# A change to a kernel

A Trainium2 kernel in raw Bass. Each change is traced through the code before it is run; then its result is given, and at the end why.

## The inputs

From the reference program:

~~~python
kernel_name = 'mk_macaron_d1_jaxref_r8_261d13'
~~~

The reference program's inputs, by name, type and shape:

~~~text
L0_attn_resid: float32 [4, 1024, 128]
L0_attn_W_Q: float32 [128, 16, 64]
L0_attn_W_K: float32 [128, 16, 64]
L0_attn_W_V: float32 [128, 16, 64]
L0_attn_W_out: float32 [64, 16, 128]
L0_attn_b_out: float32 [128]
L0_ffn_wqkv: float32 [2, 128, 1536]
L0_ffn_q_scale: float32 [2, 64]
L0_ffn_k_scale: float32 [2, 64]
L0_ffn_wo: float32 [2, 512, 128]
L0_ffn_ln_g: float32 [2, 128]
L0_ffn_ln_b: float32 [2, 128]
L0_ffn_w1: float32 [2, 128, 682]
L0_ffn_b1: float32 [2, 682]
L0_ffn_w2: float32 [2, 341, 128]
L0_ffn_b2: float32 [2, 128]
~~~

## The kernel

This version passes the check below. Parts that the changes do not touch are left out, as marked.

~~~python
from contextlib import ExitStack
import concourse.bass as bass
from concourse import mybir
F32 = mybir.dt.float32
BF16 = mybir.dt.bfloat16
F32R = mybir.dt.float32r
ACT = mybir.ActivationFunctionType
ALU = mybir.AluOpType
AX = mybir.AxisListType
P = 128
BANK = 512
GROUP = BANK // P
LN_EPS = 1e-5
NORM_FLOOR = 1e-24
MASKED = -1e30
def build_program(nc, x_in, wq_t, wk_t, wv, w_out, b_out, wqkv, qk_scale, wo, ln_g, ln_b,
                  w1, b1, w2, b2, rot_cos, rot_sin, local_mask, not_first, causal_mask, identity,
                  out):
    B, TOKENS, DIM = x_in.shape
    T = TOKENS // P
    DEPTH, _, INNER3 = wqkv.shape
    INNER = INNER3 // 3
    DH = qk_scale.shape[3]
    HEADS = INNER // DH
    PAIRS = HEADS // 2
    HID = w2.shape[1]
    HC = (HID + P - 1) // P
    HROWS = [min(P, HID - P * j) for j in range(HC)]
    NT = DEPTH * T
    W = P // 2
# ... lines 31 to 35 left out
    with ExitStack() as ctx:
        def sb(name, shape, dt=F32, at=ctx):
            return at.enter_context(nc.sbuf_tensor(name, shape, dt))
# ... lines 39 to 41 left out
        ident = sb("ident", [P, P])
# ... lines 43 to 47 left out
        wo_sb = sb("wo_sb", [P, DEPTH, PAIRS, P])
# ... lines 49 to 53 left out
        scale_row = sb("scale_row", [P, DEPTH, 2, DH])
        cos_t = sb("cos_t", [P, NT, 2, DH])
        sin_t = sb("sin_t", [P, NT, 2, DH])
        lmask = sb("lmask", [P, 3, P], BF16)
        cmask = sb("cmask", [P, 2, P], BF16)
# ... lines 59 to 64 stand in the diff
        mv = sb("mv", [P, B, 2])
        veps = sb("veps", [P, B])
        rstd = sb("rstd", [P, B])
        ln_st = sb("ln_st", [P, B, 6])
# ... lines 69 to 77 left out
        y = sb("y", [P, B, NT, P], at=local)
        h_hi = sb("h_hi", [P, 2, B, P + 4], F32R, at=local)
        h_lo = sb("h_lo", [P, 2, B, P + 4], F32R, at=local)
        sq = sb("sq", [P, 2, HEADS, DH], at=local)
        t1 = sb("t1", [P, 2, 2, HEADS, DH], at=local)
        t2 = sb("t2", [P, 2, HEADS, DH], at=local)
        ss = sb("ss", [P, 2 * HEADS], at=local)
# ... lines 85 to 87 left out
        v_cur = sb("v_cur", [P, B, INNER], at=local)
        v_mix = sb("v_mix", [P, B, INNER], at=local)
        probs = sb("probs", [P, HEADS, P], at=local)
        probs_t = sb("probs_t", [P, HEADS, P], at=local)
# ... lines 92 to 94 left out
        z_n = sb("z_n", [P, HEADS, DH], at=local)
# ... lines 96 to 122 left out
        def bank(name, n=1):
# ... lines 124 to 129 left out
        ps_z = bank("ps_z")
# ... lines 131 to 136 left out
        stack_done = sem("stack_done")
        names = """
            ln_stats ln_aggr ln_veps ln_rstd ln_out
            wqkv_hi wqkv_ready w1_hi w1_ready b1_folded b1_ready
# ... lines 141 to 147 stand in the diff
            m_made m_hi m_lo m_copied ca_stats ca_aggr ca_veps ca_rstd ca_xn ca_bias
            ca_turned ca_xn_hi ca_xn_lo ca_xn_t ca_proj ca_q_hi ca_q_ready ca_v_ready
            ca_s ca_max ca_exp ca_pt ca_pt_dve ca_pt_act ca_pv
            ca_inverted ca_rinv_ready ca_r_made ca_rt_ready ca_z_ready ca_o ca_x_added""".split()
        S = {n: sem(n) for n in names}
# ... lines 153 to 161 left out
        NU = NT * B
        SLOTS = NU + 9
        PARTS = ((0, 0), (0, 1), (1, 0))
        def slot(h):
            return GROUP * (h % 2) + h // 2
        def into(i):
            return (i + T) % NT
# ... lines 169 to 174 stand in the diff
            return 0 <= m < NT
        def pe_stack(pe, p):
            U, N = NU * p, NT * p
            def turn_in(i):
                if i < T:
                    pe.wait_ge(S["ln_out"], T * p + i + 1)
                else:
                    pe.wait_ge(S["y2_done"], N + i - T + 1)
                for b in range(B):
                    mm = pe.transpose(ps_w[:, P * b:P * b + P], y[:, b, i, :], ident[:])
                mm.then_inc(S["turned_in"], 1)
            def fold_bias():
                pe.wait_ge(const_loaded, CONSTS)
                for lay in range(DEPTH):
                    for c_ in range(2):
                        for j in range(HC):
                            at = (2 * lay + c_) * HC + j
                            cols = slice(HID * c_ + P * j, HID * c_ + P * j + HROWS[j])
                            mm = pe.matmul(ps_t[0:HROWS[j], at:at + 1], raw_w1(lay)[:, cols],
                                           b_col[:, lay:lay + 1], start=True, stop=True)
                mm.then_inc(S["b1_folded"], 1)
            for s in range(-1, SLOTS):
                i, k = divmod(s, B)
                lay = min(i, NT - 1) // T
                def project(dst, c_, b):
                    cols = slice(INNER * c_, INNER * c_ + INNER)
                    for n, (part_h, part_w) in enumerate(PARTS):
                        mm = pe.matmul(dst, (h_hi, h_lo)[part_h][:, i % 2, b, 0:P],
# ... lines 203 to 205 left out
                def project_qk():
                    if k == 0:
                        pe.wait_ge(S["h_ready"], N + i + 1)
                        if tile(i - 3):
                            pe.wait_ge(S["u_done"], HC * (N + i - 3) + 1)
# ... lines 211 to 216 left out
                def project_v():
                    wait(pe, S["v_ready"], U + s)
                    project(ps_v[:, :], 2, k).then_inc(S["v_made"], 1)
                def turn_banks_free():
                    if k == 1 and tile(i - 3):
                        pe.wait_ge(S["y2_done"], N + i - 3 + 1)
                    if k == 2 and tile(i - 2):
                        pe.wait_ge(S["hn_ready_t"], N + i - 2 + 1)
                    if k == 3 and tile(i + 1):
                        pe.wait_ge(S["h_ready"], N + i + 2)
                    if p == 0 and s == 4:
                        pe.wait_ge(S["b1_ready"], 1)
                    if k == 0 and tile(i):
                        pe.wait_ge(S["h_ready"], N + i + 1)
                    if k == 0 and tile(i - 3):
                        pe.wait_ge(S["u_done"], HC * (N + i - 3) + 2)
                def turn_qk(v):
                    pe.wait_ge(S["scaled"], U + v + 1)
                    for c_, dst, done in ((0, ps_t, "q_turned"), (1, ps_w, "k_turned")):
                        for j in range(PAIRS):
                            mm = pe.transpose(dst[:, P * j:P * j + P],
                                              t1[:, v % 2, c_, 2 * j:2 * j + 2, :], ident[:])
                        mm.then_inc(S[done], 1)
                def project_out(v):
                    pe.wait_ge(S["z_ready"], U + v + 1)
                    for j in range(PAIRS):
                        mm = pe.matmul(ps_z[:, 0:P], z_t[:, j, :], wo_sb[:, v // B // T, j, :],
                                       start=(j == 0), stop=(j == PAIRS - 1))
                    mm.then_inc(S["o_made"], 1)
                def scores(v):
# ... lines 247 to 253 left out
                    if k == 0 and tile(i - 3):
                        pe.wait_ge(S["u_done"], HC * (N + i - 3) + 3)
                    for r in range(2):
                        rows = slice(W * r, W * r + W)
                        for w in range(2):
                            kind = 2 if w or t % 2 else min(t, 1)
                            pe.matmul(ps_s[W * w:W * w + W, BANK * r:BANK * r + BANK], ident_bf[rows, rows],
                                      lmask[rows, kind, :].unsqueeze(1).broadcast_to([W, GROUP, P]),
                                      start=True, stop=False, skip_group_check=True)
                    for h in range(HEADS):
                        rows, at = slice(W * (h % 2), W * (h % 2) + W), P * slot(h)
                        for w in range(2):
                            first = 2 * (t % 2) + w - 1
                            keys = slice(first, first + 2) if first >= 0 else slice(0, 4, 3)
                            mm = pe.matmul(ps_s[W * w:W * w + W, at:at + P],
                                           q_t[rows, v % 2, h // 2, W * w:W * w + W],
                                           k_t[rows, b, h // 2, keys, :],
                                           start=False, stop=True, skip_group_check=True)
                    mm.then_inc(S["s_made"], 1)
                def turn_probs(v):
# ... lines 274 to 280 stand in the diff
                    wait(pe, S["y1_ready"], U + v)
# ... lines 282 to 299 stand in the diff
                    pe.wait_ge(S["u_done"], HC * (N + m) + HC)
                    for b in range(B):
                        for j in range(HC):
                            rows = HROWS[j] + (j == HC - 1)
                            mm = pe.matmul(ps_t[:, P * b:P * b + P], u_t[0:rows, j, P * b:P * b + P],
                                           w2_sb[0:rows, m // T, j, :], start=(j == 0), stop=(j == HC - 1))
                    mm.then_inc(S["w2_made"], 1)
                def turn_hidden(m):
                    pe.wait_ge(S["hn_ready"], N + m + 1)
                    for b in range(B):
                        mm = pe.transpose(ps_t[:, P * b:P * b + P], hn[:, b, :], ident[:])
                    mm.then_inc(S["hn_turned"], 1)
                def widen(m, j):
                    if j == 0:
                        pe.wait_ge(S["hn_ready_t"], N + m + 1)
# ... lines 315 to 323 left out
                    for c_, dst in enumerate(wide_banks(j)):
                        cols = slice(HID * c_ + P * j, HID * c_ + P * j + HROWS[j])
                        for n, (part_h, part_w) in enumerate(PARTS):
                            mm = pe.matmul(dst[0:HROWS[j], :], (w1_hi, w1_lo)[part_w][:, m // T, cols],
                                           (hn_hi, hn_lo)[part_h][:, :],
                                           start=(n == 0), stop=(n == len(PARTS) - 1))
                    mm.then_inc(S["gv_made"], 1)
# ... lines 331 to 367 left out
                if unit(s - 3):
# ... lines 369 to 378 left out
            return ((ps_qk[:, 0:BANK], ps_qk[:, BANK:2 * BANK]), (ps_t, ps_w),
                    (ps_s[:, 0:BANK], ps_s[:, BANK:2 * BANK]))[j]
        def act_stack(act, p):
# ... lines 382 to 398 stand in the diff
                    for c_ in range(3):
                        cols = slice(INNER * c_, INNER * c_ + INNER)
                        sc.copy(wqkv_hi[:, lay, cols], raw_wqkv(lay, c_))\
                          .then_inc(S["wqkv_hi"], 1)
                for lay in range(DEPTH):
                    sc.activation(w1_hi[:, lay, :], raw_w1(lay), ACT.Copy,
                                  scale=g_col[:, lay:lay + 1]).then_inc(S["w1_hi"], 1)
            for s in range(-1, SLOTS):
                i, k = divmod(s, B)
                def square():
                    act.wait_ge(S["qk_made"], U + s + 1)
                    wait(act, S["summed"], U + s)
                    sc.activation(sq[:, :, :, :], ps_qk[:, :], ACT.Square).then_inc(S["squared"], 1)
                def k_out(v):
                    first = 2 * (v // B % 2)
                    act.wait_ge(S["k_turned"], U + v + 1)
                    sc.copy(k_t[:, v % B, :, first:first + 2, :],
                            ps_w[:, :].rearrange("p (j w t) -> p j w t", j=PAIRS, w=2))\
                      .then_inc(S["k_ready"], 1)
                def p_out(v):
                    act.wait_ge(S["p_lo_turned"], U + v + 1)
                    sc.copy(probs_t[:, 0:GROUP, :], ps_t[:, :]).then_inc(S["pt_lo"], 1)
                    act.wait_ge(S["p_hi_turned"], U + v + 1)
                    sc.copy(probs_t[:, GROUP:HEADS, :], ps_w[:, :]).then_inc(S["pt_hi"], 1)
# ... lines 423 to 431 left out
                def v_out(u):
                    act.wait_ge(S["v_made"], U + u + 1)
                    if u >= B:
                        act.wait_ge(S["z_made"], U + u - B + 1)
                        act.wait_ge(v_prev[u % B], 16 * ((NT - 1) * p + u // B))
                    sc.copy(v_cur[:, u % B, :], ps_v[:, :]).then_inc(S["v_ready"], 1)
                def hidden_out(m):
                    act.wait_ge(S["hn_turned"], N + m + 1)
                    sc.copy(hn_hi[:, :], ps_t[:, :]).then_inc(S["hn_hi"], 1)
                def gelu(m, j):
                    act.wait_ge(S["gv_made"], HC * (N + m) + j + 1)
                    if j == 0:
                        wait(act, S["w2_made"], N + m)
                    sc.activation(u_t[0:HROWS[j], j, :], wide_banks(j)[1][0:HROWS[j], :], ACT.Gelu,
                                  bias=b1_col[0:HROWS[j], m // T, 1, j:j + 1]).then_inc(S["gelu_done"], 1)
                def z_out(v):
                    act.wait_ge(S["z_turned"], U + v + 1)
                    sc.copy(z_t[:, :, :], ps_z[:, :].rearrange("p (j t) -> p j t", j=PAIRS))\
                      .then_inc(S["z_ready"], 1)
                def heads_out():
                    act.wait_ge(S["m_made"], AH - 3)
                    for g, done in enumerate(("m_hi", "m_hi", "ca_pt_act", "ca_exp")):
                        src = (ps_qk, ps_s)[g // 2][:, BANK * (g % 2):BANK * (g % 2) + BANK]
                        sc.copy(m_sb[:, g // 2, GROUP * (g % 2):GROUP * (g % 2) + GROUP, 0, :],
                                src.rearrange("p (h k) -> p h k", h=GROUP)).then_inc(S[done], 1)
# ... lines 457 to 460 left out
                if unit(s) and not late:
                    square()
                if unit(s - 2):
                    k_out(s - 2)
                if unit(s) and late:
                    square()
                if unit(s - 1):
                    v_out(s - 1)
                if unit(s - 3):
                    p_out(s - 3)
                if unit(s - 2):
                    exponentials(s - 2, 0)
                if k == 1 and tile(i - 2):
# ... lines 474 to 479 stand in the diff
                    split_rest()
                wide = k == 3 and tile(i - 2)
                if wide:
# ... lines 483 to 489 stand in the diff
                    sc.activation(warm[:, 1:2], eps_t[:, 0:1], ACT.Exp)
                if p == 0 and s == NU + 4:
                    heads_out()
        def make_masks(dve):
            v = nc.vector
            dve.wait_ge(mask_loaded, MASKS)
            v.tensor_copy(ident_bf[:, :], ident[:, :])
            v.tensor_copy(cmask[:, :, :], probs[:, 3:5, :])
            v.tensor_copy(half_ident[:, :, :], probs[:, 5:7, :])
            v.tensor_copy(lmask[:, :, :], probs[:, 0:3, :]).then_inc(masks_ready, 1)
            dve.wait_ge(masks_ready, 1)
        def scale_tables(dve, lay):
            v = nc.vector
            half, tiles = DH // 2, slice(lay * T, lay * T + T)
            v.tensor_tensor(cos_t[:, tiles, :, :], cos_t[:, tiles, :, :],
                            scale_row[:, lay, :, :].unsqueeze(1).broadcast_to([P, T, 2, DH]), ALU.mult)
            for lo, hi in ((0, half), (half, 0)):
# ... lines 507 to 517 left out
        def split_w1(dve):
# ... lines 519 to 524 left out
            for lay in range(DEPTH):
                dve.wait_ge(S["w1_hi"], lay + 1)
                v.scalar_tensor_tensor(w1_lo[:, lay, :], raw_w1(lay), g_col[:, lay:lay + 1],
                                       w1_hi[:, lay, :], ALU.mult, ALU.subtract).then_inc(S["w1_ready"], 1)
# ... lines 529 to 560 left out
        def dve_stack(dve, p):
            v = nc.vector
            U, N = NU * p, NT * p
            for s in range(-1, SLOTS):
                i, k = divmod(s, B)
                def place_rest(m):
                    par, src = m % 2, ps_w[:, :].rearrange("p (b t) -> p b t", b=B)
                    dve.wait_ge(S["h_hi"], 2 * (N + m) + 1)
                    v.tensor_tensor(h_lo[0:W, par, :, 0:P], src[0:W], h_hi[0:W, par, :, 0:P], ALU.subtract)
                    dve.wait_ge(S["h_hi"], 2 * (N + m) + 2)
                    v.tensor_tensor(h_lo[W:P, par, :, 1:P + 1], src[W:P], h_hi[W:P, par, :, 1:P + 1],
                                    ALU.subtract).then_inc(S["h_ready"], 1)
                def invert(u):
                    dve.wait_ge(S["exp_done"], U + u + 1)
                    wait(dve, S["z_normed"], U + u)
# ... lines 576 to 580 left out
                def rotate_cos():
                    dve.wait_ge(S["squared"], U + s + 1)
                    wait(dve, S["k_turned"], U + s - 1)
                    v.tensor_tensor(t1[:, s % 2, :, :, :], ps_qk[:, :].rearrange("p (c h d) -> p c h d", c=2, h=HEADS),
                                    cos_t[:, i, :, :].unsqueeze(2).broadcast_to([P, 2, HEADS, DH]),
                                    ALU.mult).then_inc(S["rot_cos"], 1)
                def rotate_sin():
                    wait(dve, S["rotated"], U + s)
                    half = DH // 2
                    src = ps_qk[:, :].rearrange("p (c h d) -> p c h d", c=2, h=HEADS)
                    for lo, hi in ((0, half), (half, 0)):
                        rot = v.tensor_tensor(
                            t2[:, :, :, lo:lo + half], src[:, :, :, hi:hi + half],
                            sin_t[:, i, :, lo:lo + half].unsqueeze(2).broadcast_to([P, 2, HEADS, half]),
                            ALU.mult)
                    rot.then_inc(S["rot_sin"], 1)
                def sum_squares():
                    dve.wait_ge(S["squared"], U + s + 1)
# ... lines 599 to 606 stand in the diff
                    v.tensor_tensor(y[:, b, into(m), :], y[:, b, m, :], ps_z[:, 0:P], ALU.add)\
                     .then_inc(S["y1_ready"], 1)
                def row_max(u):
                    dve.wait_ge(S["s_made"], U + u + 1)
                    wait(dve, S["exp_done"], U + u - 1)
# ... lines 612 to 624 stand in the diff
                    wait(dve, S["hn_ready"], N + m)
                    for b in range(B):
                        st = v.bn_stats(stats[:, b, :], h2[:, b, :])
                    st.then_inc(S["c_stats"], 1)
                    dve.wait_ge(S["c_stats"], N + m + 1)
# ... lines 630 to 633 left out
                def hidden_rest(m):
                    dve.wait_ge(S["hn_hi"], N + m + 1)
                    v.tensor_tensor(hn_lo[:, :], ps_t[:, :], hn_hi[:, :], ALU.subtract)\
                     .then_inc(S["hn_ready_t"], 1)
                def gate(m, j):
                    dve.wait_ge(S["gelu_done"], HC * (N + m) + j + 1)
                    v.scalar_tensor_tensor(u_t[0:HROWS[j], j, :], wide_banks(j)[0][0:HROWS[j], :],
                                           b1_col[0:HROWS[j], m // T, 0, j:j + 1],
                                           u_t[0:HROWS[j], j, :], ALU.add, ALU.mult)\
                     .then_inc(S["u_done"], 1)
                def add_ffn(m):
                    dve.wait_ge(S["w2_made"], N + m + 1)
                    if m + 1 < NT:
                        dve.wait_ge(S["h2_copied"], h2_count(p, m + 1))
                    v.tensor_tensor(y[:, :, into(m), :], y[:, :, into(m), :],
                                    ps_t[:, :].rearrange("p (b f) -> p b f", b=B),
                                    ALU.add).then_inc(S["y2_done"], 1)
                def finish_tile(m):
                    t = into(m)
                    dve.wait_ge(S["y2_done"], N + m + 1)
                    v.scalar_tensor_tensor(x[:, :, t, :], y[:, :, t, :], 0.5, x[:, :, t, :],
                                           ALU.mult, ALU.add).then_inc(stack_done, 1)
                    if p == 0:
                        dve.wait_ge(stack_done, t + 1)
# ... lines 658 to 663 stand in the diff
                        st.then_inc(S["ca_aggr"], 1)
                def heads_rest():
                    for g, (ready, n, done) in enumerate((("m_hi", 1, "ca_x_added"), ("m_hi", 2, "ca_pt_dve"),
                                                          ("ca_pt_act", 1, "m_lo"), ("ca_exp", 1, "ca_z_ready"))):
                        dve.wait_ge(S[ready], n)
                        src = (ps_qk, ps_s)[g // 2][:, BANK * (g % 2):BANK * (g % 2) + BANK]
                        pairs = slice(GROUP * (g % 2), GROUP * (g % 2) + GROUP)
                        v.tensor_tensor(m_sb[:, g // 2, pairs, 1, :], src.rearrange("p (h k) -> p h k", h=GROUP),
                                        m_sb[:, g // 2, pairs, 0, :], ALU.subtract).then_inc(S[done], 1)
# ... lines 673 to 678 left out
                if unit(s - 3):
                    invert(s - 3)
                if unit(s - 2):
# ... lines 682 to 684 left out
                if unit(s):
                    rotate_cos()
                if unit(s - 4):
                    add_attention(s - 4)
                if unit(s - 2):
                    row_max(s - 2)
                if unit(s):
                    rotate_sin()
                if unit(s - 3):
                    norm_z(s - 3)
                if k == 1 and tile(i - 2):
                    hidden_rest(i - 2)
                if k == 2 and tile(i + 1):
# ... lines 698 to 703 stand in the diff
                    enter_stats(dve, p, 1)
                if p == 0 and s == 1:
# ... lines 706 to 721 stand in the diff
                    scale_tables(dve, 1)
# ... lines 723 to 728 stand in the diff
            for s in range(SLOTS):
                i, k = divmod(s, B)
                def add_rotated():
# ... lines 732 to 734 left out
                def normalise():
                    pool.wait_ge(S["clamped"], U + s + 1)
                    wait(pool, S["scaled"], U + s)
                    g.tensor_tensor(rn[:, :], ss[:, :], minus_half[:, :], ALU.pow).then_inc(S["powered"], 1)
# ... lines 739 to 741 left out
                    g.tensor_tensor(t1[:, s % 2, :, :, :], t1[:, s % 2, :, :, :],
                                    r.broadcast_to([P, 2, HEADS, DH]), ALU.mult).then_inc(S["scaled"], 1)
                def hidden_norm(m):
                    pool.wait_ge(S["c_agg"], N + m + 1)
                    wait(pool, S["hn_turned"], N + m)
                    g.tensor_tensor(veps[:, :], mv[:, :, 1], eps_t[:, 0:B], ALU.add).then_inc(S["c_eps"], 1)
                    pool.wait_ge(S["c_eps"], N + m + 1)
                    g.tensor_tensor(rstd[:, :], veps[:, :], minus_half[:, 0:B], ALU.pow)\
                     .then_inc(S["c_rstd"], 1)
                    pool.wait_ge(S["c_rstd"], N + m + 1)
                    for b in range(B):
                        st = g.tensor_scalar(hn[:, b, :], h2[:, b, :], mv[:, b, 0:1], rstd[:, b:b + 1],
                                             ALU.subtract, ALU.mult)
                    st.then_inc(S["hn_ready"], 1)
                def enter_causal(t):
# ... lines 757 to 762 left out
                    st = g.tensor_scalar(xn[:, t, :], x[:, 0, t, :], ca_mv[:, 0, t, 0:1], ca_rstd[:, 0, t:t + 1],
                                         ALU.subtract, ALU.mult)
# ... lines 765 to 767 left out
                    hidden_norm(i - 2)
                if unit(s):
                    add_rotated()
# ... lines 771 to 779 stand in the diff
                if k == 2 and tile(i - 1) and (i - 1) % T == 0:
                    if p == 0:
                        pool.wait_ge(S["wqkv_ready"], 3 * DEPTH)
                    wait(pool, S["hn_ready"], N + i - 1)
                    pool.wait_ge(S["scaled"], U + s + 1)
                    g.memset(h2[0:1, :, W:P], 0.0).then_inc(S["row_zeroed"], 1)
                    pool.wait_ge(S["row_zeroed"], DEPTH * p + (i - 1) // T + 1)
        HALF = T // 2
        UNITS = 2 * T
        assert HALF == GROUP and T * P == 2 * BANK
        def groups(i):
            return (i + GROUP) // GROUP
# ... lines 792 to 809 left out
        def pe_causal(pe):
            pe.wait_ge(S["y2_done"], NT)
            def scores(n, par, i, tail):
# ... lines 813 to 821 left out
                for c0 in range(0, keys, BANK):
                    c1 = c0 + max(2 * P, min(keys - c0, BANK))
                    for m, (part_q, part_k) in enumerate(PARTS):
                        for h in range(2):
                            r = slice(W * h, W * h + W)
                            pe.matmul((ps_qk, ps_s)[h][:, at + c0:at + c1],
                                      qm[r, par, 0, part_q, P * i:P * i + P], qm[r, par, 1, part_k, c0:c1],
                                      start=(m == 0), stop=(m == len(PARTS) - 1 and keys > c0 + BANK),
                                      skip_group_check=True)
                for half in range(2):
                    for h in range(2):
                        r = slice(W * h, W * h + W)
                        mm = pe.matmul((ps_qk, ps_s)[h][:, at + P * i:at + P * i + P], half_ident[r, half, :],
                                       cmask[r, half, :], start=False, stop=(half == 1), skip_group_check=True)
                        if half:
                            mm.then_inc(S["ca_s"], 1)
            def turn(n, i, h):
                pe.wait_ge(S["ca_exp"], 1 + UNITS * n + 2 * i + h + 1)
                for g in range(groups(i)):
                    k = groups_before(i, h, g)
                    dst, read = ((ps_v, "ca_pt_dve"), (ps_t, "ca_pt_act"))[k % 2]
                    pe.wait_ge(S[read], 1 + EV * n + k // 2)
                    for kt in range(GROUP * g, min(i + 1, GROUP * g + GROUP)):
                        mm = pe.transpose(dst[:, P * (kt % GROUP):P * (kt % GROUP) + P],
                                          ca_p[:, i % 2, h, P * kt:P * kt + P], ident[:])
                    mm.then_inc(S["ca_pt"], 1)
            def values(n, par, i):
# ... lines 849 to 855 left out
                for kt in range(i + 1):
                    for h in range(2):
                        mm = pe.matmul(ps_z[W * h:W * h + W, P * (i % HALF):P * (i % HALF) + P],
                                       va[:, par, kt, W * h:W * h + W], ca_pt[:, i % 2, h, kt, :],
                                       start=(kt == 0), stop=(kt == i), skip_group_check=True)
                mm.then_inc(S["ca_pv"], 1)
            def spread_inverses(n, half):
                pe.wait_ge(S["ca_rinv_ready"], 2 * n + half + 1)
                for i in range(HALF * half, HALF * half + HALF):
                    mm = pe.transpose(ps_w[:, P * (i % HALF):P * (i % HALF) + P],
                                      ca_rinv[:, i % HALF, :, :], ident[:])
                mm.then_inc(S["ca_r_made"], 1)
            def project_out(n, pair, half):
                pe.wait_ge(S["ca_z_ready"], 1 + 2 * n + half + 1)
                for i in range(HALF):
                    mm = pe.matmul(ps_w[:, P * i:P * i + P], ca_z[:, P * i:P * i + P],
                                   wout_sb[:, pair, :], start=True, stop=True)
                mm.then_inc(S["ca_o"], 1)
            def project(n, pair, par, g, dst=ps_w):
                if g == 0:
                    pe.wait_ge(S["m_copied"], 16 * n + 16)
                if g < 4:
                    for m, (part_m, part_x) in enumerate(PARTS):
                        mm = pe.matmul(dst[:, 0:BANK], m_cur[:, par, g // 2, part_m, :],
                                       xn_parts[:, part_x, BANK * (g % 2):BANK * (g % 2) + BANK],
                                       start=(m == 0), stop=(m == len(PARTS) - 1))
                else:
                    for kt in range(GROUP * (g - 4), GROUP * (g - 3)):
                        mm = pe.matmul(dst[:, P * (kt % GROUP):P * (kt % GROUP) + P],
# ... lines 885 to 887 left out
            def start(b, n):
# ... lines 889 to 891 left out
                for t in range(T):
                    mm = pe.transpose(ps_qk[:, P * t:P * t + P], xn[:, t, :], ident[:])
# ... lines 894 to 982 left out
        def act_causal(act):
            sc = nc.scalar
# ... lines 985 to 1049 left out
        def dve_causal(dve):
# ... lines 1051 to 1077 left out
            def z_out(n, half):
                dve.wait_ge(S["ca_rt_ready"], 2 * n + half + 1)
                dve.wait_ge(S["ca_pv"], T * n + HALF * (half + 1))
                v.tensor_tensor(ca_z[:, :], ps_z[:, :], ca_rt[:, :], ALU.mult).then_inc(S["ca_z_ready"], 1)
# ... lines 1082 to 1176 left out
        def load_rest(sp):
# ... lines 1178 to 1185 left out
            for dst, src in masks:
                sp.dma_start(dst, src).then_inc(mask_loaded, 16)
# ... lines 1188 to 1197 left out
            for dst, src in rest:
                sp.dma_start(dst, src).then_inc(const_loaded, 16)
        def sp_stack(sp, p):
            U, N = NU * p, NT * p
# ... lines 1202 to 1204 left out
            def load_heads():
                sp.wait_ge(S["z_made"], NU)
                for c_, src in enumerate((wq_t, wk_t)):
                    for r in range(2):
                        sp.dma_start(wqk_sb[W * r:W * r + W, c_, :, :],
                                     src.rearrange("k (j r) n -> k r j n", r=2)[:, r, :, :]).then_inc(wqk_loaded, 16)
            for s in range(SLOTS):
                i, k = divmod(s, B)
                if NU <= s < NU + B:
                    m, b = NT - 1, s - NU
                    sp.wait_ge(S["y1_ready"], U + B * m + b + 1)
                    sp.wait_ge(S["hn_ready"], N + m)
                    sp.dma_start(h2[:, b, 0:W], y[:, b, into(m), 0:W]).then_inc(S["h2_copied"], 16)
                    sp.dma_start(h2[1:P, b, W:P], y[0:P - 1, b, into(m), W:P]).then_inc(S["h2_copied"], 16)
# ... lines 1219 to 1225 stand in the diff
                    if p == 0 and m == 0:
                        sp.wait_ge(S["wqkv_ready"], 3 * DEPTH)
                    sp.wait_ge(S["y1_ready"], U + B * (m + 1))
                    wait(sp, S["hn_ready"], N + m)
                    sp.dma_start(h2[:, :, 0:W], y[:, :, into(m), 0:W]).then_inc(S["h2_copied"], 16)
                    sp.dma_start(h2[1:P, :, W:P], y[0:P - 1, :, into(m), W:P]).then_inc(S["h2_copied"], 16)
                    if m % T:
                        sp.dma_start(h2[0:1, :, W:P], y[P - 1:P, :, into(m - 1), W:P])\
                          .then_inc(S["h2_copied"], 16)
                if unit(s):
                    own = W * (i % 2)
                    sp.wait_ge(S["v_ready"], U + s + 1)
                    if p or s:
                        sp.wait_ge(S["zeroed"], 3 * p + 2)
                    sp.dma_start(v_mix[own:own + W, k, :], v_cur[0:W, k, :]).then_inc(v_own[k], 16)
                if unit(s + 1) and s + 1 >= B:
                    b, prev = (s + 1) % B, W - W * ((s + 1) // B % 2)
                    sp.wait_ge(S["z_made"], U + s - 2)
                    sp.dma_start(v_mix[prev:prev + W, b, :], v_cur[W:P, b, :]).then_inc(v_prev[b], 16)
# ... lines 1245 to 1263 left out
        def _(sp):
# ... lines 1265 to 1268 left out
            for dst, src in first:
                sp.dma_start(dst, src).then_inc(first_loaded, 16)
            for dst, src in ((scale_row[:, :, :, :], qk_scale), *tables[0:2]):
                sp.dma_start(dst, src).then_inc(rot_loaded, 16)
            load_rest(sp)
            sp_stack(sp, 0)
            sp.wait_ge(S["h2_copied"], h2_count(0, NT - 1))
            for dst, src in ((wv_sb[:, :], wv), (wout_sb[:, :, :], w_out)):
                sp.dma_start(dst, src).then_inc(heads_loaded, 16)
            sp_causal(sp)
            sp_stack(sp, 1)
            sp.wait_ge(S["h2_copied"], h2_count(1, NT - 1))
# ... lines 1281 to 1288 left out
        def _(act):
            act.wait_ge(first_loaded, FIRST)
            act.wait_ge(powers_ready, 1)
            for c_ in range(3):
                cols = slice(INNER * c_, INNER * c_ + INNER)
                nc.scalar.copy(wqkv_hi[:, 0, cols], raw_wqkv(0, c_)).then_inc(S["wqkv_hi"], 1)
# ... lines 1295 to 1308 left out
                    dve_causal(dve)
                    dve.wait_ge(S["ca_x_added"], 1 + 2 * APAIRS * B)
        @block.gpsimd
# ... lines 1312 to 1317 stand in the diff
                if p == 1:
                    pool.wait_ge(S["ca_x_added"], 1 + 2 * APAIRS * B)
                pool_enter(pool, p, 0)
                g.memset(k_t[:, :, :, 3, :], 0.0).then_inc(S["zeroed"], 1)
                pool.wait_ge(S["zeroed"], 3 * p + 1)
                g.memset(v_mix[W:P, :, :], 0.0).then_inc(S["zeroed"], 1)
                pool.wait_ge(S["zeroed"], 3 * p + 2)
                pool.wait_ge(S["wqkv_ready"], 3)
                g.memset(u_t[W:P, HC - 1, :], 1.0).then_inc(S["zeroed"], 1)
# ... lines 1327 to 1355 left out
    own, before = np.where(j <= i, 0.0, MASKED), np.where(j >= i, 0.0, MASKED)
    nothing = np.full((w, w), MASKED)
# ... lines 1358 to 1394 left out
~~~

## The check

Each version is built for the chip and then run in the instruction-level simulator with its race detector on. The run must end, and the outputs must be finite and agree with the reference within bounds. A version can fail by a data race, a semaphore race, a deadlock, NaN or inf, wrong values, a read of memory that it has not written, or a refusal by the build. The simulator fills memory that was never written with NaN and refuses most reads of bytes that still belong to an earlier tile.

## Change 1, to the kernel above

~~~diff
--- before.py
+++ after.py
@@ -59,6 +59,7 @@
         half_ident = sb("half_ident", [P, 2, P], BF16)
         minus_half = sb("minus_half", [P, 2 * HEADS])
         eps_t = sb("eps_t", [P, T])
+        norm_floor = sb("norm_floor", [P, 2 * HEADS])
         spare = sb("spare", [P, 1])
         warm = sb("warm", [P, 2])
         stats = sb("stats", [P, B, 6])
@@ -141,7 +142,7 @@
             zeroed row_zeroed turned_in h_hi h_ready
             qk_made squared rot_cos rot_sin rotated summed clamped powered scaled
             q_turned k_turned q_ready k_ready s_made max_ready exp_done inverted
-            p_lo_turned p_hi_turned pt_lo pt_hi v_made v_ready z_made z_normed z_turned z_ready
+            p_lo_turned p_hi_turned pt_lo pt_hi v_made v_ready z_lo_made z_made z_lo_normed z_normed z_turned z_ready
             o_made y1_ready
             h2_copied c_stats c_agg c_eps c_rstd hn_ready hn_turned hn_hi hn_ready_t
             gv_made gelu_done u_done w2_made y2_done
@@ -169,6 +170,10 @@
         def h2_count(p, m):
             last = 3 * (B - 1) if m == NT - 1 else 0
             return 16 * ((3 * NT - DEPTH + 3 * (B - 1)) * p + 3 * (m + 1) - (m // T + 1) + last)
+        def in_halves(v):
+            return v % B >= 2
+        def halves(p, v):
+            return NU // 2 * p + 2 * (v // B) + v % B - 1
         def unit(v):
             return 0 <= v < NU
         def tile(m):
@@ -274,7 +279,7 @@
                     pe.wait_ge(S["exp_done"], U + v + 1)
                     for g, dst, done in ((0, ps_t, "p_lo_turned"), (1, ps_w, "p_hi_turned")):
                         for j in range(GROUP):
-                            mm = pe.transpose(dst[:, P * j:P * j + P], probs[:, GROUP * g + j, :], ident[:])
+                            mm = pe.transpose(dst[:, P * j:P * j + P], probs[:, slot(GROUP * g + j), :], ident[:])
                         mm.then_inc(S[done], 1)
                 def values(v):
                     m, b = v // B, v % B
@@ -282,18 +287,23 @@
                     pe.wait_ge(S["v_ready"], U + v + 1)
                     pe.wait_ge(v_own[b], 16 * (N + m + 1))
                     wait(pe, v_prev[b], 16 * ((NT - 1) * p + m))
-                    pe.wait_ge(S["pt_lo"], U + v + 1)
-                    pe.wait_ge(S["pt_hi"], U + v + 1)
-                    for h in range(HEADS):
-                        for w in range(2):
-                            mm = pe.matmul(ps_z[W * w:W * w + W, DH * h:DH * h + DH],
-                                           probs_t[:, slot(h), W * w:W * w + W],
-                                           (v_mix, v_cur)[w][:, b, DH * h:DH * h + DH],
-                                           start=True, stop=True, skip_group_check=True)
-                    mm.then_inc(S["z_made"], 1)
+                    for half, ready, done in ((0, "pt_lo", "z_lo_made"), (1, "pt_hi", "z_made")):
+                        pe.wait_ge(S[ready], U + v + 1)
+                        for h in range(GROUP * half, GROUP * half + GROUP):
+                            for w in range(2):
+                                mm = pe.matmul(ps_z[W * w:W * w + W, DH * h:DH * h + DH],
+                                               probs_t[:, h, W * w:W * w + W],
+                                               (v_mix, v_cur)[w][:, b, DH * h:DH * h + DH],
+                                               start=True, stop=True, skip_group_check=True)
+                        mm.then_inc(S[done], 1)
                 def turn_z(v):
-                    pe.wait_ge(S["z_normed"], U + v + 1)
+                    if in_halves(v):
+                        pe.wait_ge(S["z_lo_normed"], halves(p, v))
+                    else:
+                        pe.wait_ge(S["z_normed"], U + v + 1)
                     for j in range(PAIRS):
+                        if j == PAIRS // 2 and in_halves(v):
+                            pe.wait_ge(S["z_normed"], U + v + 1)
                         mm = pe.transpose(ps_z[:, P * j:P * j + P], z_n[:, 2 * j:2 * j + 2, :], ident[:])
                     mm.then_inc(S["z_turned"], 1)
                 def narrow(m):
@@ -382,17 +392,17 @@
             U, N = NU * p, NT * p
             sc = nc.scalar
             def place_tile(i):
-                act.wait_ge(S["turned_in"], N + i + 1)
                 wait(act, S["h_ready"], N + i)
                 par, src = i % 2, ps_w[:, :].rearrange("p (b t) -> p b t", b=B)
+                if i % T:
+                    for part in (h_lo, h_hi):
+                        sc.copy(part[W:P, par, :, 0], part[W:P, 1 - par, :, P])
+                act.wait_ge(S["turned_in"], N + i + 1)
+                if i % T == 0:
+                    for part in (h_lo, h_hi):
+                        sc.activation(part[W:P, par, :, 0], src[W:P, :, 0], ACT.Copy, scale=0.0)
                 sc.copy(h_hi[0:W, par, :, 0:P], src[0:W]).then_inc(S["h_hi"], 1)
-                sc.copy(h_hi[W:P, par, :, 1:P + 1], src[W:P])
-                for part in (h_lo, h_hi):
-                    if i % T:
-                        e = sc.copy(part[W:P, par, :, 0], part[W:P, 1 - par, :, P])
-                    else:
-                        e = sc.activation(part[W:P, par, :, 0], src[W:P, :, 0], ACT.Copy, scale=0.0)
-                e.then_inc(S["h_hi"], 1)
+                sc.copy(h_hi[W:P, par, :, 1:P + 1], src[W:P]).then_inc(S["h_hi"], 1)
             def split_rest():
                 act.wait_ge(const_loaded, CONSTS)
                 for lay in range(1, DEPTH):
@@ -474,6 +484,8 @@
                     hidden_out(i - 2)
                 if k == 2 and tile(i + 1):
                     place_tile(i + 1)
+                if k == 2 and unit(s - 3):
+                    z_out(s - 3)
                 if unit(s - 2):
                     exponentials(s - 2, 1)
                 if p == 0 and s == 3:
@@ -483,7 +495,7 @@
                     sc.activation(warm[:, 0:1], eps_t[:, 0:1], ACT.Gelu)
                     gelu(i - 2, 0)
                     gelu(i - 2, 1)
-                if unit(s - 3):
+                if k != 2 and unit(s - 3):
                     z_out(s - 3)
                 if wide:
                     gelu(i - 2, 2)
@@ -599,8 +611,9 @@
                     wait(dve, S["powered"], U + s)
                     v.tensor_reduce(ss[:, :], sq[:, :, :, :].rearrange("p c h d -> p (c h) d"),
                                     AX.X, ALU.add).then_inc(S["summed"], 1)
+                def clamp():
                     dve.wait_ge(S["summed"], U + s + 1)
-                    v.tensor_scalar(ss[:, :], ss[:, :], NORM_FLOOR, None, ALU.max).then_inc(S["clamped"], 1)
+                    v.tensor_tensor(ss[:, :], ss[:, :], norm_floor[:, :], ALU.max).then_inc(S["clamped"], 1)
                 def add_attention(u):
                     m, b = u // B, u % B
                     dve.wait_ge(S["o_made"], U + u + 1)
@@ -612,13 +625,16 @@
                     v.tensor_reduce(nmax[:, u % 2, :], ps_s[:, :].rearrange("p (h c) -> p h c", h=HEADS),
                                     AX.X, ALU.max, negate=True).then_inc(S["max_ready"], 1)
                 def norm_z(u):
-                    dve.wait_ge(S["z_made"], U + u + 1)
                     dve.wait_ge(S["inverted"], U + u + 1)
                     wait(dve, S["z_turned"], U + u)
                     r = rinv[:, :].rearrange("p (r j) -> p j r", r=2).unsqueeze(3)
-                    v.tensor_tensor(z_n[:, :, :].rearrange("p (j r) d -> p j r d", r=2),
-                                    ps_z[:, :].rearrange("p (j r d) -> p j r d", r=2, d=DH),
-                                    r.broadcast_to([P, PAIRS, 2, DH]), ALU.mult).then_inc(S["z_normed"], 1)
+                    cut = (0, PAIRS // 2, PAIRS) if in_halves(u) else (0, PAIRS)
+                    for a, c in zip(cut, cut[1:]):
+                        dve.wait_ge(S["z_made" if c == PAIRS else "z_lo_made"], U + u + 1)
+                        v.tensor_tensor(z_n[:, 2 * a:2 * c, :].rearrange("p (j r) d -> p j r d", r=2),
+                                        ps_z[:, P * a:P * c].rearrange("p (j r d) -> p j r d", r=2, d=DH),
+                                        r[:, a:c].broadcast_to([P, c - a, 2, DH]), ALU.mult)\
+                         .then_inc(S["z_normed" if c == PAIRS else "z_lo_normed"], 1)
                 def hidden_stats(m):
                     dve.wait_ge(S["h2_copied"], h2_count(p, m))
                     dve.wait_ge(S["row_zeroed"], DEPTH * p + m // T + 1)
@@ -658,6 +674,9 @@
                         for b in range(B):
                             st = v.bn_stats(ca_stat[:, b, t, :], x[:, b, t, :])
                         st.then_inc(S["ca_stats"], 1)
+                def leave_stats(m):
+                    t = into(m)
+                    if p == 0:
                         dve.wait_ge(S["ca_stats"], t + 1)
                         for b in range(B):
                             st = v.bn_aggr(ca_mv[:, b, t, :], ca_stat[:, b, t, :])
@@ -698,6 +717,10 @@
                     place_rest(i + 1)
                 if unit(s):
                     sum_squares()
+                if k == 0 and tile(i - 3):
+                    add_ffn(i - 3)
+                if unit(s):
+                    clamp()
                 if s == 0:
                     if p == 0:
                         dve.wait_ge(x_loaded, 16 * B)
@@ -706,16 +729,16 @@
                     make_masks(dve)
                 if p == 0 and s == 3:
                     split_w1(dve)
-                if k == 0 and tile(i - 3):
-                    add_ffn(i - 3)
                 if p == 0 and s == NU + 4:
                     heads_rest()
-                if k == 1 and i + 2 < T:
+                if k == 3 and i + 2 < T:
                     enter_stats(dve, p, i + 2)
-                if k == 1 and T <= i - 3 < NT - 1:
+                leaves = k == 3 and T <= i - 3 < NT - 1
+                if leaves:
                     finish_tile(i - 3)
                 if k == 0 and i - 3 == NT - 1:
                     finish_tile(i - 3)
+                    leave_stats(i - 3)
                 if p == 0 and s == 4:
                     split_wqkv(dve, 1)
                 if p == 0 and s == 5:
@@ -723,6 +746,10 @@
                 if k == 3 and tile(i - 2):
                     for j in range(HC):
                         gate(i - 2, j)
+                        if leaves and j == 0:
+                            leave_stats(i - 3)
+                elif leaves:
+                    leave_stats(i - 3)
         def pool_stack(pool, p):
             g = nc.gpsimd
             U, N = NU * p, NT * p
@@ -771,9 +798,9 @@
                     normalise()
                 if s == 0:
                     pool_enter(pool, p, 1)
-                if k == 1 and i + 2 < T:
+                if k == 3 and i + 2 < T:
                     pool_enter(pool, p, i + 2)
-                if p == 0 and k == 1 and T <= i - 3 < NT - 1:
+                if p == 0 and k == 3 and T <= i - 3 < NT - 1:
                     enter_causal(i - 3 - T)
                 if p == 0 and k == 0 and i - 3 == NT - 1:
                     enter_causal(T - 1)
@@ -1219,7 +1246,7 @@
                     sp.dma_start(h2[0:1, b, W:P], y[P - 1:P, b, into(m - 1), W:P]).then_inc(S["h2_copied"], 16)
                 if p == 0 and s == NU + B - 2:
                     load_heads()
-                if p == 1 and k == 2 and T <= i - 3 < NT - 1:
+                if p == 1 and k == 3 and T <= i - 3 < NT - 1:
                     store_tile(i - 3 - T)
                 if k == B - 1 and tile(i - 1) and i - 1 < NT - 1:
                     m = i - 1
@@ -1312,6 +1339,7 @@
         def _(pool):
             g = nc.gpsimd
             g.memset(minus_half[:, :], -0.5)
+            g.memset(norm_floor[:, :], NORM_FLOOR)
             g.memset(eps_t[:, :], LN_EPS).then_inc(powers_ready, 1)
             pool.wait_ge(powers_ready, 1)
             for p in range(2):
~~~

### Trace

1. Hunks in order.
 - SBUF gains `norm_floor`, [128, 2*HEADS] F32.
 - Semaphores gain `z_lo_made` and `z_lo_normed`.
 - `in_halves` and `halves` are new helpers.
 - `turn_probs` reads `probs` by `slot`; `values` reads `probs_t[:, h]` and signals twice on `ps_z`.
 - `turn_z` waits in two parts for units with `v % B >= 2`.
 - `place_tile` moves the column-0 copies of `h_lo`/`h_hi` forward; the second `h_hi` increment moves to the `h_hi[W:P]` copy.
 - `z_out` moves earlier at k == 2.
 - `clamp` leaves `sum_squares` and becomes a `tensor_tensor`; `add_ffn` now stands before it.
 - `norm_z` is cut in two for the late units.
 - `finish_tile` loses its aggregation to `leave_stats`.
 - `enter_stats`, `pool_enter`, `finish_tile` and `enter_causal` move from k == 1 to k == 3, and `store_tile` from k == 2 to k == 3.
 - A memset of `norm_floor` is added on GpSimd.

2. Who writes `norm_floor` before `clamp` reads it? GpSimd's `g.memset(norm_floor[:, :], NORM_FLOOR)` precedes the `eps_t` memset that increments `powers_ready`. Each Q7 core takes instructions in turn, and completion needs all eight cores, so the later memset's increment covers the earlier one. ScalarE does `act.wait_ge(powers_ready, 1)` before any square; `clamp` waits `summed`, whose producer waits `squared`. The chain closes. Both inputs are SBUF F32 of equal shape starting at partition 0, so the operand is legal for VectorE.

3. Head order. `slot(h) = 4*(h%2) + h//2` gives 0,4,1,5 for heads 0..3 and 2,6,3,7 for 4..7. `probs_t[:, 0:4]` therefore holds heads 0..3, and `values` reads `probs_t[:, h]`. The low transpose now needs both exponential halves, but `pe.wait_ge(S["exp_done"], U + v + 1)` stands before both groups. `rinv` rearranged `(r j) -> j r` still gives slot 4r+j for head 2j+r, and `r[:, a:c]` selects matching pairs.

4. Counts. With B = 4, `halves(0, 2)` = 1, `halves(0, 3)` = 2, `halves(0, 6)` = 3; the last unit NU-1 gives 2*(NT-1)+2 = 2*NT = NU/2, so p = 1 starts at the right base. `z_lo_made` increments for every unit and is waited at U+u+1. `z_normed` still increments once per unit, on the final piece, so `invert`'s wait keeps its meaning.

5. Bytes of `ps_z` and `z_n`. The low `norm_z` reads columns 0:256 after `z_lo_made`, while PE may write 256:512. `turn_z` then overwrites 0:256 after `z_lo_normed`, while VectorE may read 256:512. Pairs 2 and 3 wait `z_normed`. `z_n` pieces are disjoint too, and the next unit's first write waits `z_turned`. No byte is touched by two unordered accesses.

6. Does the bank matter? `ps_z` is used at 512 fp32 columns, hence one 2 KiB bank over all four quadrants. For v = 2, after `z_lo_made` nothing orders the high matmuls with VectorE's low read. The Trainium skill's PSUM page says a TensorE write and a VectorE read of one bank and quadrant collide even at disjoint columns. On silicon this is a real exposure. Whether the check's detector works by bank here or by bytes cannot be read from the code. The suspicion stays open as the strongest one against the change.

7. `place_tile`: does a column-0 copy overwrite data still read? For tile j = i+1 at slot (i, 2), the buffer half `j % 2` was last read by PE for tile j-2, whose last unit is 4i-1. `turned_in` no longer guards it. However, `v_out(s - 1)` runs earlier in that ScalarE slot, waiting `v_made` for unit 4i+1; `v_made` comes after all projections of unit 4i-1 on PE, whose matmuls complete in order. The source column P is tile j-1, complete at `wait(act, S["h_ready"], N + i)`. That wait also covers VectorE's `h_lo` write. When `i % T == 0`, the zero copy follows `turned_in`.

8. Two `h_hi` increments per tile remain. ScalarE is strict FIFO, so the second covers column 0. VectorE reads `src[0:W]` after the first increment while ScalarE reads `src[W:P]`: quadrants 0-1 against 2-3, which do not collide.

9. `z_out` before `exponentials(s - 2, 1)` at k == 2: can it block? `z_turned(s-3)` needs `norm_z(s-3)`, which follows `row_max(s-2)`; that needs `s_made`, not the exponential of s-2. `place_rest`, after `norm_z`, needs `place_tile`, which is before `z_out`. PE's full slot order is left out, but no printed wait closes a cycle.

10. `add_ffn(i-3)` before `clamp(s)`: it waits `w2_made` and `h2_count(p, i-2)`. The SP copy for tile i-2 is queued at slot (i-1, 3), needing only units through 4i-5 and `hn_ready` of tile i-3. For m = NT-2, s = NU+4 and the last copies are at NU+3. No printed wait there needs `clamp(s)`.

11. k == 3 moves. `leaves` implies `tile(i-2)`, so `leave_stats` always runs after gate 0. Pool's `enter_causal` waits at the end of slot (i, 3), after `normalise`, so gate 0 does not need anything behind it. SP's `store_tile` follows `finish_tile` in the same slot. Tile i+2 is turned in a tile later, so `ln_out` is in time.

12. One boundary: VectorE loops from s = -1, where `divmod(-1, 4)` is (-1, 3). The new `if k == 3 and i + 2 < T` would call `enter_stats(dve, p, 1)` there, and again at s == 0, while Pool starts at s = 0. Whether slot -1 leaves the body early lies in lines 673-678, left out. Since k == 2 never meets tile 0, that slot must have its own placement code, so an early exit is possible but unshown. No finding rests on it.

13. Weighing. Counts, bytes and waits that are printed close. The riskiest new access is the high half of `values` beside the low read of `ps_z`: byte-disjoint columns and the split waits on `z_lo_made`, `z_lo_normed` and `z_normed` close it for data, though not for the bank. A detector by bank would give B first. The slot -1 question ranks second. The forecast is a pass, with a substantial margin for the bank.

Verdict before the run: it passes the check (chance of passing: 60 in 100).

### Result

The version failed with a data race.

~~~text
PsumBankConflict: PSUM bank conflict (core 0): DVE READ(ps_z) and the earlier PE WRITE(ps_z) both use PSUM bank 7, partitions 0-31, and nothing orders them: the earlier instruction is PE instruction #273 and engine DVE is only synchronized with PE instructions through #266.
Prior Instruction I-1334 :  PE Matmult out=[dt.float32@ps_z_set+448:[[512, 64], [1, 64]]] in=[dt.float32@v_mix_set+1472:[[2048, 128], [1, 64]], dt.float32@probs_t_set+896:[[1024, 128], [1, 64]]] start_tensor_calc=True stop_tensor_calc=True tile_size=(128, 64) tile_position=(0, 0) 
Current Instruction I-20090 : DVE TensorTensor wait:S[z_lo_made]>=3 out=[dt.float32@z_n_set:[[512, 128], [1, 256]]] in=[dt.float32@ps_z_set:[[512, 128], [1, 256]], dt.float32@rinv_set:[[8, 128], [1, 2], [4, 2], [0, 64]]] op=AluOpType.mult  update:S[z_lo_normed]++1
~~~

## Trying a fix

Step 6 found it: `z_lo_made>=3` (unit 2) covers PE #266; #273, head 7's `ps_z_set+448` write, shares bank 7 with VectorE's [1,256] read. A repair must separate bank accesses; `turn_z` after `z_lo_normed` has the same slip. Whole-bank waits mend both, since all eight banks look taken.

~~~diff
--- before.py
+++ after.py
@@ -143,5 +143,5 @@
             qk_made squared rot_cos rot_sin rotated summed clamped powered scaled
             q_turned k_turned q_ready k_ready s_made max_ready exp_done inverted
-            p_lo_turned p_hi_turned pt_lo pt_hi v_made v_ready z_lo_made z_made z_lo_normed z_normed z_turned z_ready
+            p_lo_turned p_hi_turned pt_lo pt_hi v_made v_ready z_made z_normed z_turned z_ready
             o_made y1_ready
             h2_copied c_stats c_agg c_eps c_rstd hn_ready hn_turned hn_hi hn_ready_t
@@ -171,8 +171,4 @@
             last = 3 * (B - 1) if m == NT - 1 else 0
             return 16 * ((3 * NT - DEPTH + 3 * (B - 1)) * p + 3 * (m + 1) - (m // T + 1) + last)
-        def in_halves(v):
-            return v % B >= 2
-        def halves(p, v):
-            return NU // 2 * p + 2 * (v // B) + v % B - 1
         def unit(v):
             return 0 <= v < NU
@@ -288,5 +284,5 @@
                     pe.wait_ge(v_own[b], 16 * (N + m + 1))
                     wait(pe, v_prev[b], 16 * ((NT - 1) * p + m))
-                    for half, ready, done in ((0, "pt_lo", "z_lo_made"), (1, "pt_hi", "z_made")):
+                    for half, ready in ((0, "pt_lo"), (1, "pt_hi")):
                         pe.wait_ge(S[ready], U + v + 1)
                         for h in range(GROUP * half, GROUP * half + GROUP):
@@ -296,13 +292,8 @@
                                                (v_mix, v_cur)[w][:, b, DH * h:DH * h + DH],
                                                start=True, stop=True, skip_group_check=True)
-                        mm.then_inc(S[done], 1)
+                    mm.then_inc(S["z_made"], 1)
                 def turn_z(v):
-                    if in_halves(v):
-                        pe.wait_ge(S["z_lo_normed"], halves(p, v))
-                    else:
-                        pe.wait_ge(S["z_normed"], U + v + 1)
+                    pe.wait_ge(S["z_normed"], U + v + 1)
                     for j in range(PAIRS):
-                        if j == PAIRS // 2 and in_halves(v):
-                            pe.wait_ge(S["z_normed"], U + v + 1)
                         mm = pe.transpose(ps_z[:, P * j:P * j + P], z_n[:, 2 * j:2 * j + 2, :], ident[:])
                     mm.then_inc(S["z_turned"], 1)
@@ -626,14 +617,11 @@
                                     AX.X, ALU.max, negate=True).then_inc(S["max_ready"], 1)
                 def norm_z(u):
+                    dve.wait_ge(S["z_made"], U + u + 1)
                     dve.wait_ge(S["inverted"], U + u + 1)
                     wait(dve, S["z_turned"], U + u)
                     r = rinv[:, :].rearrange("p (r j) -> p j r", r=2).unsqueeze(3)
-                    cut = (0, PAIRS // 2, PAIRS) if in_halves(u) else (0, PAIRS)
-                    for a, c in zip(cut, cut[1:]):
-                        dve.wait_ge(S["z_made" if c == PAIRS else "z_lo_made"], U + u + 1)
-                        v.tensor_tensor(z_n[:, 2 * a:2 * c, :].rearrange("p (j r) d -> p j r d", r=2),
-                                        ps_z[:, P * a:P * c].rearrange("p (j r d) -> p j r d", r=2, d=DH),
-                                        r[:, a:c].broadcast_to([P, c - a, 2, DH]), ALU.mult)\
-                         .then_inc(S["z_normed" if c == PAIRS else "z_lo_normed"], 1)
+                    v.tensor_tensor(z_n[:, :, :].rearrange("p (j r) d -> p j r d", r=2),
+                                    ps_z[:, :].rearrange("p (j r d) -> p j r d", r=2, d=DH),
+                                    r.broadcast_to([P, PAIRS, 2, DH]), ALU.mult).then_inc(S["z_normed"], 1)
                 def hidden_stats(m):
                     dve.wait_ge(S["h2_copied"], h2_count(p, m))
~~~

VectorE now reads `ps_z` only after the last matmul, and PE transposes only after the single read, so both overlaps close. The low matmuls still start at `pt_lo`; head order and the moved work stay. `z_made` and `z_normed` keep one increment per unit, and two semaphores disappear. The remaining risk is a fault hidden later: the slot -1 call, the moved `place_tile` copies, or the k == 3 schedule. The printed waits argue for a pass. Chance of passing: 85 in 100.

The patched version passed the check.

The pass confirms that ordering whole accesses to `ps_z` clears the message. It does not test the `turn_z` wait alone, and the patched version was not run on a chip. This cures the fault. It gives up the split of `norm_z` and `turn_z` and their overlap, while the high matmuls alone still wait for `pt_hi`. "all eight banks look taken" rests partly on the left-out `bank` lines and is likely from the printed uses.

## Why change 1 failed

The rule that decides is order by bank and quadrant, not by address; the message applies it and the Trainium skill's PSUM page states it. Before the change, the `z_made` wait in `norm_z` and the single `z_normed` wait in `turn_z` kept the two engines apart on the bank. By that page a chip would be harmed where the accesses overlap: `PSUM_COLLISION`, status 1004 and wrong reads (not run).

The trace in hindsight. Step 6 stopped short at its end. It had the pair, the single bank and the skill's rule that disjoint columns still collide, then said "Whether the check's detector works by bank here or by bytes cannot be read from the code". That is so, but the rule that the step cites already made the pair a fault. Step 13 then leaned on byte-disjoint columns to forecast a pass.

Step 5 was true of bytes, but its "No byte is touched by two unordered accesses" is not the test for PSUM. It also described the second instance, in `turn_z`, without carrying it to the bank question in step 6.

Step 12's question about slot -1 stood open. The patched version keeps the `k == 3` line for `enter_stats`, and it passes, so no failure of this check arises there.

To carry over. When a change splits a wait on a PSUM tile so that one of PE, VectorE and ScalarE starts on columns that another has finished, check whether the other's remaining accesses, reads as well as writes, fall in the same 2 KiB bank and 32-partition quadrant; disjoint columns do not make the pair safe.
